# A change to a kernel

A Trainium2 kernel in raw Bass. Each change is traced through the code before it is run; then its result is given, and at the end why.

## The inputs

From the reference program:

~~~python
kernel_name = 'mk_gnn_preln_d2_gnn_r64_d02b62'
~~~

The reference program's inputs, by name, type and shape:

~~~text
x: float32 [50000, 128]
src: int32 [25000]
dst: int32 [25000]
edge_attr_128: float32 [25000, 128]
L0_gnn_W_pre: float32 [128, 256]
L0_gnn_b_pre: float32 [128]
L0_gnn_W_post: float32 [128, 1664]
L0_gnn_b_post: float32 [128]
L0_gnn_W_lin: float32 [128, 128]
L0_gnn_b_lin: float32 [128]
L1_gnn_W1: float32 [256, 256]
L1_gnn_b1: float32 [256]
L1_gnn_W2: float32 [256, 128]
L1_gnn_b2: float32 [128]
~~~

## The kernel

This version passes the check below. Parts that the changes do not touch are left out, as marked.

~~~python
import math
import concourse.bass as bass
from concourse import mybir
ALU = mybir.AluOpType
ACT = mybir.ActivationFunctionType
F32 = mybir.dt.float32
BF16 = mybir.dt.bfloat16
F32R = mybir.dt.float32r
I32 = mybir.dt.int32
P = 128
TILES = 4
CHUNK = P * TILES
LN_EPS = 1e-5
STD_EPS = 1e-5
# ... lines 15 to 17 left out
SCALERS = 3
MX, MN, ME, SD = range(AGGS)
def build(nc, x, src, dst, edge_attr, w_pre, b_pre, w_post, b_post, w_lin, b_lin, w1, b1, w2, b2, out):
    N, F = x.shape
    E = src.shape[0]
    HID = w1.shape[1]
    assert F == P and HID == 2 * P and N >= CHUNK and N < FAR
    NODE_CHUNKS = -(-N // CHUNK)
    EDGE_CHUNKS = -(-E // CHUNK)
    ROWS = 2 * EDGE_CHUNKS
# ... lines 28 to 31 left out
    LAST_EDGE_ROWS = E - (EDGE_CHUNKS - 1) * CHUNK
# ... lines 33 to 36 left out
    def sb(name, shape, dt=F32):
        return nc.alloc_sbuf_tensor(name, shape, dt)
    bank = [nc.alloc_psum_tensor(f"bank{i}", [P, CHUNK], F32) for i in range(8)]
    sems = {}
    def sem(name):
        if name not in sems:
            sems[name] = nc.alloc_semaphore(name)
        return sems[name]
    ident = sb("ident", [P, P])
    w_pre_sb = sb("w_pre_sb", [P, 2 * P])
    attr = sb("attr", [P, 4, TILES, P])
    w_post_sb = attr[:].rearrange("p s j f -> p (s j f)")[:, 0:13 * P]
# ... lines 49 to 54 stand in the diff
    w1_hi = sb("w1_hi", [P, 2, HID], F32R)
    w1_lo = sb("w1_lo", [P, 2, HID], F32R)
    w2_sb = sb("w2_sb", [P, 2, P])
    w1_attr = sb("w1_attr", [P, HID])
# ... lines 59 to 93 left out
    scale = sb("scale", [P, 2, ROWS, 2])
    nx1 = sb("nx1", [P, 2, TILES, P])
    nx1b = sb("nx1b", [P, 4, TILES, P])
# ... lines 97 to 103 stand in the diff
    nsd1 = sb("nsd1", [P, 2, TILES])
    nrs1 = sb("nrs1", [P, 2, TILES])
    nbn2 = sb("nbn2", [P, 2, TILES, 6])
    nmv2 = sb("nmv2", [P, 2, TILES, 2])
    nsd2 = sb("nsd2", [P, 2, TILES])
    nrs2 = sb("nrs2", [P, 2, TILES])
    nms2 = sb("nms2", [P, 2, TILES])
    xs = sb("xs", [P, 4, TILES, P])
    nx = xs
    xd = sb("xd", [P, 4, TILES, P])
    xdc = sb("xdc", [P, 4, TILES, P])
    nxc = xdc[:, 2:4]
    keep = sb("keep", [P, 4, CHUNK], BF16)
    reset = sb("reset", [P, 4, CHUNK], BF16)
    lift = sb("lift", [P, 4, CHUNK], BF16)
    inv = sb("inv", [P, 4, CHUNK])
    idx = sb("idx", [P, 4, 2, TILES], I32)
    stats_go = sb("stats_go", [P, 1])
    gather_go = sb("gather_go", [P, 1])
    oidx = sb("oidx", [P, 4, TILES], I32)
    amp_att = sb("amp_att", [P, 4, 2, TILES])
    bn1 = sb("bn1", [P, 2, 2 * TILES, 6])
# ... lines 126 to 138 stand in the diff
    run_min = sb("run_min", [P, 2, CHUNK])
    run_sum = sb("run_sum", [P, 2, CHUNK])
    run_sq = sb("run_sq", [P, 2, CHUNK])
    run_attr = sb("run_attr", [P, 2, CHUNK])
    mean_b = sb("mean_b", [P, CHUNK])
    mean_b2 = sb("mean_b2", [P, CHUNK])
    sq_mean = sb("sq_mean", [P, CHUNK])
    var = sb("var", [P, CHUNK])
    var_pos = sb("var_pos", [P, CHUNK])
    attr_mean = sb("attr_mean", [P, 2, CHUNK])
    part = sb("part", [P, 2, P])
    part2 = sb("part2", [P, 2, P])
    x1 = nx1
    x1b = nx1b
    bn2 = sb("bn2", [P, 2, TILES, 6])
# ... lines 154 to 158 left out
    h2t = nh2t
    h2l = nh2l
# ... lines 161 to 167 stand in the diff
    def run_passes(eng, node_step, edge_step):
        for k in range(N_LO, N_LOOP):
            node_step(k, 0)
        with eng.Fori(0, N_LOOPS) as i:
            for u in range(NU):
                node_step(N_LOOP + u, i)
        for k in range(N_LOOP + N_LOOPS * NU, N_HI):
            node_step(k, 0)
            if k - N_HI >= E_LO:
                edge_step(k - N_HI, 0)
# ... lines 178 to 184 left out
    def node(c):
        return 0 <= c < NODE_CHUNKS
    def edge(c):
        return 0 <= c < EDGE_CHUNKS
# ... lines 189 to 191 left out
    with nc.Block() as block:
        @block.sync
        def _(sp):
# ... lines 195 to 224 left out
            def node_step(k, i):
                c = k + 6
                if node(c):
                    if c >= 4:
# ... lines 229 to 235 stand in the diff
                        sp.wait_ge(sem(f"n_stored{(c - 1) % 2}"), 16 * ((c - 1) // 2 + 1))
                    sp.dma_start(node_rows(out, c, i), nout[:, c % 2]).then_inc(sem(f"n_stored{c % 2}"), 16)
            def edge_step(k, i):
                c = k + 4
                if edge(c):
# ... lines 241 to 247 left out
                    for dst_sb, row in ((keep, keep_row), (reset, reset_row), (lift, lift_row), (inv, inv_row)):
                        sp.dma_start(dst_sb[:, s, :],
                                     row[bass.ds(c * CHUNK + i * (EU * CHUNK), CHUNK)]
                                     .rearrange("(a w) -> a w", a=1).to_broadcast([P, CHUNK])).then_inc(m, 16)
                    a = sem(f"e_attr_in{s}")
                    if c < EDGE_CHUNKS - 1:
                        rows = edge_attr[bass.ds(c * CHUNK + i * (EU * CHUNK), CHUNK), :]
# ... lines 255 to 264 left out
        def _(pool):
            fixed = sem("ident_ready")
# ... lines 267 to 272 left out
            def node_step(k, i):
                c = k
                if node(c):
# ... lines 276 to 280 left out
                    pool.tensor_tensor(nx1b[:, c % 4], nx1[:, c % 2], b2_all[:], ALU.add).then_inc(sem("n_x1b"), 1)
                c = k + 2
                if node(c):
                    pool.wait_ge(sem(f"n_in{c % 4}"), 16 * (c // 4 + 1) + 16 * i)
# ... lines 285 to 290 stand in the diff
                    pool.wait_ge(sem("e_mixed"), TILES * (c + 1) + TILES * EU * i)
                    if c >= 4:
                        pool.wait_ge(sem("e_out"), c - 3 + EU * i)
                    if c == 0:
                        pool.wait_ge(sem("n_out"), NODE_CHUNKS)
                    pool.tensor_tensor(x1b[:, c % 4], x1[:, c % 2], b2_all[:], ALU.add).then_inc(sem("e_x1b"), 1)
                c = k + 2
                if edge(c):
                    pool.wait_ge(sem(f"e_gathered{c % 4}"), 16 * 2 * TILES * (c // 4 + 1) + 16 * 2 * TILES * i)
                    if c == 2:
                        pool.wait_ge(sem("n_x1"), NODE_CHUNKS)
                    if c >= 4:
                        pool.wait_ge(sem("e_mixed"), TILES * (c - 3) + TILES * EU * i)
                    pool.tensor_tensor(xdc[:, c % 4], xd[:, c % 4], edge_const[:], ALU.add).then_inc(sem("e_xdc"), 1)
                    t = bass.ds(2 * c + (2 * EU) * i, 2)
                    pool.tensor_copy(amp_att[:, c % 4].rearrange("p w (r h) -> p w r h", h=2), scale[:, :, t, :]).then_inc(sem("e_scale"), 1)
# ... lines 307 to 323 left out
                        pool.wait_ge(sem("n_norm1"), NODE_CHUNKS)
# ... lines 325 to 327 left out
                        pool.wait_ge(sem("e_norm1"), c - 3 + EU * i)
                        pool.wait_ge(sem("e_norm1d"), c - 3 + EU * i)
# ... lines 330 to 355 left out
                        pool.wait_ge(sem("e_u_psum"), 2 * (c - 1) + 2 * EU * i)
# ... lines 357 to 364 left out
        def _(pe):
# ... lines 366 to 370 left out
            pe.wait_ge(sem("weights_copied"), 1)
            for b in range(13):
                mm = pe.matmul(bank[1 + b // 4][:, b % 4 * P:(b % 4 + 1) * P], w_post_sb[:, b * P:(b + 1) * P], w_lin_t[:],
# ... lines 374 to 377 left out
            pe.wait_ge(sem("comb_copied"), 1)
            pe.wait_ge(sem("lone_std_ready"), 1)
            for s in range(SCALERS):
                mm = pe.matmul(bank[6][:, 0:P], lone_std[:, s, :], comb_agg[:, SD, s, :], start=(s == 0), stop=(s == SCALERS - 1))
# ... lines 382 to 394 left out
            def node_step(k, i):
                c = k + 1
                if node(c):
                    pe.wait_ge(sem("n_norm1"), c + 1 + NU * i)
                    if c >= 1:
                        pe.wait_ge(sem("n_ht"), c + NU * i)
                    for j in range(TILES):
                        mm = pe.transpose(bank[0][:, j * P:(j + 1) * P], nh[:, c % 2, j, :], ident[:])
                    mm.then_inc(sem("n_turn1"), 1)
                c = k - 1
                if node(c):
                    pe.wait_ge(sem("n_norm2"), c + 1 + NU * i)
                    if c >= 1:
                        pe.wait_ge(sem("n_h2l"), c + NU * i)
# ... lines 409 to 415 stand in the diff
                        pe.wait_ge(sem("n_out"), c + NU * i)
                    for j in range(TILES):
                        for m in range(2):
                            mm = pe.matmul(bank[5][:, j * P:(j + 1) * P], nut[:, c % 2, m, j * P:(j + 1) * P], w2_sb[:, m, :],
                                           start=(m == 0), stop=(m == 1))
                    mm.then_inc(sem("n_out_psum"), 1)
                c = k + 1
                if node(c):
# ... lines 424 to 426 left out
                    for j in range(TILES):
# ... lines 428 to 434 stand in the diff
                        if c >= 1:
                            pe.wait_ge(sem("n_ut"), 2 * c - 1 + m + 2 * NU * i)
# ... lines 437 to 443 stand in the diff
                    pe.wait_ge(sem("n_out"), NODE_CHUNKS)
                if c == 0 and j == 1:
                    pe.wait_ge(sem("n_ut"), 2 * NODE_CHUNKS)
                if j >= 2:
                    pe.wait_ge(sem("e_mixed"), TILES * c + j - 1 + TILES * EU * i)
                elif c >= 1:
                    pe.wait_ge(sem("e_mixed"), TILES * (c - 1) + j + 3 + TILES * EU * i)
                cols = slice(j * P, (j + 1) * P)
                for a in range(AGGS):
                    if j == 0:
                        pe.wait_ge(sem(f"e_agg{a}"), c + 1 + EU * i)
# ... lines 455 to 462 stand in the diff
                    pe.wait_ge(sem("e_norm1"), c + 1 + EU * i)
                    if c == 0:
                        pe.wait_ge(sem("n_ht"), NODE_CHUNKS)
                        pe.wait_ge(sem("n_x1"), NODE_CHUNKS)
                    if c >= 3:
                        pe.wait_ge(sem("e_h2l"), c - 2 + EU * i)
                    for j in range(TILES):
                        mm = pe.transpose(bank[0][:, j * P:(j + 1) * P], hs[:, c % 2, j, :], ident[:])
                    mm.then_inc(sem("e_turned_s"), 1)
                    pe.wait_ge(sem("e_norm1d"), c + 1 + EU * i)
                    if c >= 3:
                        pe.wait_ge(sem("e_ut"), 2 * (c - 2) + 2 * EU * i)
                    for j in range(TILES):
                        mm = pe.transpose(bank[1][:, j * P:(j + 1) * P], hd[:, c % 2, j, :], ident[:])
                    mm.then_inc(sem("e_turned_d"), 1)
                c = k
                if edge(c):
                    pe.wait_ge(sem(f"e_attr_in{c % 4}"),
                               16 * (c // 4 + 1) + 16 * i + (16 if c == EDGE_CHUNKS - 1 else 0))
                    if c == 0:
                        pe.wait_ge(sem("n_h2l"), NODE_CHUNKS)
                    if c >= 1:
                        pe.wait_ge(sem("e_attr_run"), c + EU * i)
                    for j in range(TILES):
                        mm = pe.transpose(bank[2][:, j * P:(j + 1) * P], attr[:, c % 4, j, :], ident[:])
                    mm.then_inc(sem("e_turned_attr"), 1)
                    layer0(c, 0, i)
                c = k + 1
                if edge(c):
# ... lines 492 to 495 left out
                    pe.matmul(bank[3][:], ws_t[:], hst[:, c % 2, :], start=True, stop=True).then_inc(sem("e_b_psum"), 1)
# ... lines 497 to 503 stand in the diff
                    if not edge(k + 1) and c >= 1:
                        pe.wait_ge(sem("e_h2l"), c + EU * i)
                    for j in range(TILES):
                        mm = pe.transpose(bank[0][:, j * P:(j + 1) * P], h2[:, c % 2, j, :], ident[:])
                    mm.then_inc(sem("e_turned2"), 1)
                c = k
                if edge(c):
# ... lines 511 to 517 stand in the diff
                    for m, b in ((0, 7), (1, 1)):
# ... lines 519 to 529 stand in the diff
                c = k - 1
                if edge(c):
                    pe.wait_ge(sem("e_ut"), 2 * (c + 1) + 2 * EU * i)
                    for j in range(TILES):
                        for m in range(2):
                            mm = pe.matmul(bank[7][:, j * P:(j + 1) * P], ut[:, c % 2, m, j * P:(j + 1) * P], w2_sb[:, m, :],
                                           start=(m == 0), stop=(m == 1))
                    mm.then_inc(sem("e_out_psum"), 1)
# ... lines 538 to 542 left out
        def _(act):
            act.wait_ge(sem("count_ready"), 1)
            act.activation(to_turn[0:ROWS, 3, :], count[0:ROWS, :], ACT.Ln, bias=1.0).then_inc(sem("amp_ready"), 1)
            act.wait_ge(sem("eps_ready"), 1)
            def node_step(k, i):
# ... lines 548 to 551 left out
                        act.wait_ge(sem("n_rs2"), c - 1 + NU * i)
# ... lines 553 to 555 left out
                    act.wait_ge(sem("n_turn1"), c + 1 + NU * i)
# ... lines 557 to 560 left out
                if node(c):
                    act.wait_ge(sem("n_turn2"), c + 1 + NU * i)
                    if c >= 2:
                        act.wait_ge(sem("n_u_psum"), 2 * (c - 1) + 2 * NU * i)
                    act.activation(nh2t[:, c % 2, :], bank[2][:], ACT.Relu).then_inc(sem("n_h2t"), 1)
                c = k + 3
                if node(c):
                    act.wait_ge(sem("n_mv1"), c + 1 + NU * i)
                    if c >= 2:
                        act.wait_ge(sem("n_rs1"), c - 1 + NU * i)
                    act.activation(nsd1[:, c % 2, :], nmv1[:, c % 2, :, 1], ACT.Sqrt, bias=eps_col[:]).then_inc(sem("n_sd1"), 1)
                c = k
                if node(c):
                    b = c % 2
                    act.wait_ge(sem("n_ms2"), c + 1 + NU * i)
                    if c >= 2:
                        act.wait_ge(sem("n_turn2"), c - 1 + NU * i)
                    for j in range(TILES):
# ... lines 579 to 585 stand in the diff
                        if c >= 2:
                            act.wait_ge(sem("n_out_psum"), c - 1 + NU * i)
                        act.activation(nut[:, c % 2, m, :], bank[6 + m][:], ACT.Relu, bias=b1_col[:, m:m + 1]).then_inc(sem("n_ut"), 1)
            def edge_step(k, i):
                c = k - 1
                if edge(c):
# ... lines 592 to 594 left out
                    act.activation(sd2[:, c % 2, :], mv2[:, c % 2, :, 1], ACT.Sqrt, bias=eps_col[:]).then_inc(sem("e_sd2"), 1)
                c = k + 1
                if edge(c):
                    act.wait_ge(sem("e_turned_s"), c + 1 + EU * i)
                    if c == 0:
                        act.wait_ge(sem("n_y_psum"), NODE_CHUNKS)
# ... lines 601 to 605 left out
                        act.wait_ge(sem("e_layer0"), TILES * (c - 1) + TILES * EU * i)
                    act.activation(hdt[:, c % 2, :], bank[1][:], ACT.Relu).then_inc(sem("e_hdt"), 1)
                c = k - 1
                if edge(c):
# ... lines 610 to 613 left out
                    for j in range(TILES):
                        last = act.activation(h2[:, b, j, :], x1[:, b, j, :], ACT.Identity,
                                              scale=rs2[:, b, j:j + 1], bias=ms2[:, b, j:j + 1])
                    last.then_inc(sem("e_norm2"), 1)
                c = k + 2
                if edge(c):
                    act.wait_ge(sem("e_mv1"), c + 1 + EU * i)
                    if c >= 2:
                        act.wait_ge(sem("e_rs1"), c - 1 + EU * i)
                    act.activation(sd1[:, c % 2, :], mv1[:, c % 2, :, 1], ACT.Sqrt, bias=eps_col[:]).then_inc(sem("e_sd1"), 1)
# ... lines 624 to 628 left out
                    act.activation(bsq[:, c % 2, :], bank[3][:], ACT.Square).then_inc(sem("e_bsq"), 1)
# ... lines 630 to 641 stand in the diff
                    if c >= 2:
                        act.wait_ge(sem("e_u_psum"), 2 * (c - 1) + 2 * EU * i)
                    act.activation(h2t[:, c % 2, :], bank[0][:], ACT.Relu).then_inc(sem("e_h2t"), 1)
                def hidden(m, b):
                    c = k - 1
                    act.wait_ge(sem("e_u_psum"), 2 * c + m + 1 + 2 * EU * i)
                    if c >= 2:
                        act.wait_ge(sem("e_out_psum"), c - 1 + EU * i)
                    act.activation(ut[:, c % 2, m, :], bank[b][:], ACT.Relu, bias=b1_col[:, m:m + 1]).then_inc(sem("e_ut"), 1)
# ... lines 651 to 668 left out
                        act.wait_ge(sem("e_layer0"), TILES * (c - 1) + TILES * EU * i)
# ... lines 670 to 672 left out
        def _(dve):
            chain = sem("dve_setup")
            done = [0]
            def after(ins):
                ins.then_inc(chain, 1)
                done[0] += 1
                dve.wait_ge(chain, done[0])
# ... lines 680 to 683 left out
            for s, v in enumerate((1.0, log2, 1.0 / log2)):
                last = dve.memset(lone_std[:, s, :], math.sqrt(STD_EPS) * v)
            last.then_inc(sem("lone_std_ready"), 1)
            dve.wait_ge(sem("weights_turned"), 1)
            dve.tensor_copy(w_lin_t[:], bank[0][:, 0:P])
            dve.tensor_copy(wd_t[:], bank[0][:, P:2 * P])
# ... lines 690 to 696 stand in the diff
            dve.tensor_copy(comb_x[:], bank[1][:, 0:P])
            for b in range(1, 13):
# ... lines 699 to 704 stand in the diff
                last.then_inc(sem("const_ready"), 1)
            dve.wait_ge(sem("const_ready"), TILES)
            dve.wait_ge(sem("const_psum"), 2)
            for j in range(TILES):
                last = dve.tensor_tensor(lone_const[:, j, :], bank[6][:, 0:P], edge_const[:, j, :], ALU.add)
                last.then_inc(sem("const_ready"), 1)
            R = slice(0, ROWS)
# ... lines 712 to 715 left out
            after(dve.tensor_copy(dst_f[R], dst_i[R]))
            dve.tensor_scalar(to_turn[R, 1, :], dst_f[R, 1:RW + 1], float(N - 1), None, ALU.min).then_inc(sem("to_turn_ready"), 1)
            dve.tensor_tensor(first[R], dst_f[R, 1:RW + 1], dst_f[R, 0:RW], ALU.not_equal)
            after(dve.tensor_tensor(final[R], dst_f[R, 1:RW + 1], dst_f[R, 2:RW + 2], ALU.not_equal))
            dve.tensor_scalar(keep_sb[R], first[R], -1.0, 1.0, ALU.mult, ALU.add)
            dve.tensor_scalar(reset_sb[R], first[R], RESET, None, ALU.mult)
            dve.tensor_scalar(lift_sb[R], first[R], -RESET, None, ALU.mult)
# ... lines 723 to 736 left out
            dve.scalar_tensor_tensor(count[R], pos1[R], 1.0, seg_start[R], ALU.add, ALU.subtract).then_inc(sem("count_ready"), 1)
            dve.wait_ge(sem("count_ready"), 1)
            dve.reciprocal(inv_count[R], count[R]).then_inc(sem("masks_done"), 1)
            dve.wait_ge(sem("amp_ready"), 1)
            dve.reciprocal(to_turn[R, 4, :], to_turn[R, 3, :]).then_inc(sem("to_turn_ready"), 2)
            for n in range(5):
                for h in range(2):
                    dve.wait_ge(sem("turned"), 2 * n + h + 1)
                    to = index[:, n, :, h] if n < 3 else scale[:, n - 3, :, h]
                    dve.tensor_copy(to, bank[h][:, 0:ROWS]).then_inc(sem("turned_out"), 1)
            def node_step(k, i):
                if node(k + 3):
                    c, b, s = k + 3, (k + 3) % 2, (k + 3) % 4
                    dve.wait_ge(sem(f"n_in{s}"), 16 * (c // 4 + 1) + 16 * i)
                    for j in range(TILES):
                        last = dve.bn_stats(nbn1[:, b, j, :], nx[:, s, j, :])
                    last.then_inc(sem("n_bn1"), 1)
                    dve.wait_ge(sem("n_bn1"), c + 1 + NU * i)
# ... lines 755 to 763 stand in the diff
                if node(k):
                    c, b = k, k % 2
                    dve.wait_ge(sem("n_sd2"), c + 1 + NU * i)
# ... lines 767 to 799 stand in the diff
                        dve.wait_ge(sem(f"n_stored{b}"), 16 * (c // 2) + 8 * NU * i)
                    dve.tensor_tensor(nout[:, b], bank[5][:].rearrange("p (j f) -> p j f", j=TILES), nx1b[:, c % 4],
                                      ALU.add).then_inc(sem("n_out"), 1)
                if node(k + 1):
# ... lines 804 to 809 left out
                    dve.tensor_tensor(nx1[:, b], bank[1][:].rearrange("p (j f) -> p j f", j=TILES), nxc[:, b],
                                      ALU.add).then_inc(sem("n_x1"), 1)
                    dve.wait_ge(sem("n_x1"), c + 1 + NU * i)
                    for j in range(TILES):
                        last = dve.bn_stats(nbn2[:, b, j, :], nx1[:, b, j, :])
                    last.then_inc(sem("n_bn2"), 1)
                    dve.wait_ge(sem("n_bn2"), c + 1 + NU * i)
                    dve.memset(stats_go[:], 0.0)
# ... lines 818 to 842 stand in the diff
                    for n, rows in ((0, xs), (1, xd)):
                        for j in range(TILES):
# ... lines 845 to 851 stand in the diff
                        dve.wait_ge(sem("e_norm2"), c - 1 + EU * i)
                    dve.reciprocal(rs2[:, b, :], sd2[:, b, :]).then_inc(sem("e_rs2"), 1)
                    dve.wait_ge(sem("e_rs2"), c + 1 + EU * i)
                    dve.scalar_tensor_tensor(ms2[:, b, :], mv2[:, b, :, 0], -1.0, rs2[:, b, :],
                                             ALU.mult, ALU.mult).then_inc(sem("e_ms2"), 1)
                if edge(k + 2):
                    b = k % 2
# ... lines 859 to 885 stand in the diff
                        dve.wait_ge(sem("e_attr_run"), c + EU * i)
                    if c >= 2:
                        dve.wait_ge(sem("e_attr_mean"), c - 1 + EU * i)
# ... lines 889 to 940 stand in the diff
                    dve.scalar_tensor_tensor(agg[:, b, ME, :], bank[4][:], b_pre_col[:], mean_b[:],
                                             ALU.add, ALU.add).then_inc(sem(f"e_agg{ME}"), 1)
# ... lines 943 to 945 left out
                        dve.wait_ge(sem("e_var_pos"), c + EU * i)
# ... lines 947 to 961 stand in the diff
                    if c == 0:
                        for n in range(2):
                            dve.wait_ge(sem(f"n_stored{n}"), 16 * ((NODE_CHUNKS - n + 1) // 2))
                    if c >= 2:
# ... lines 966 to 973 stand in the diff
            run_passes(dve, node_step, edge_step)
# ... lines 975 to 990 left out
~~~

## The check

Each version is built for the chip and then run in the instruction-level simulator with its race detector on. The run must end, and the outputs must be finite and agree with the reference within bounds. A version can fail by a data race, a semaphore race, a deadlock, NaN or inf, wrong values, a read of memory that it has not written, or a refusal by the build. The simulator fills memory that was never written with NaN and refuses most reads of bytes that still belong to an earlier tile.

## Change 1, to the kernel above

~~~diff
--- before.py
+++ after.py
@@ -49,6 +49,10 @@
     w_lin_sb = sb("w_lin_sb", [P, P])
     w_lin_t = sb("w_lin_t", [P, P])
     wd_t = sb("wd_t", [P, P])
+    wd_hi = sb("wd_hi", [P, P], F32R)
+    wd_lo = sb("wd_lo", [P, P], F32R)
+    comb_x_hi = sb("comb_x_hi", [P, P], F32R)
+    comb_x_lo = sb("comb_x_lo", [P, P], F32R)
     ws_t = sb("ws_t", [P, P])
     comb_x = sb("comb_x", [P, P])
     comb_agg = sb("comb_agg", [P, AGGS, SCALERS, P])
@@ -97,7 +101,7 @@
     nh2 = sb("nh2", [P, 2, TILES, P])
     nh2t = sb("nh2t", [P, 2, CHUNK], F32R)
     nut = sb("nut", [P, 2, 2, CHUNK])
-    nh2l = sb("nh2l", [P, CHUNK], F32R)
+    nh2l = sb("nh2l", [P, 2, CHUNK], F32R)
     nout = sb("nout", [P, 2, TILES, P])
     nbn1 = sb("nbn1", [P, 2, TILES, 6])
     nmv1 = sb("nmv1", [P, 2, TILES, 2])
@@ -126,13 +130,14 @@
     mv1 = sb("mv1", [P, 2, 2 * TILES, 2])
     sd1 = sb("sd1", [P, 2, 2 * TILES])
     rs1 = sb("rs1", [P, 2, 2 * TILES])
-    ms1 = sb("ms1", [P, 2, TILES])
+    ms1 = sb("ms1", [P, 2, 2 * TILES])
     hs = sb("hs", [P, 2, TILES, P])
     nh = hs
     hd = sb("hd", [P, 2, TILES, P])
     hst = sb("hst", [P, 2, CHUNK])
     nht = hst
-    hdt = sb("hdt", [P, 2, CHUNK])
+    hdt = sb("hdt", [P, 2, CHUNK], F32R)
+    hdl = sb("hdl", [P, 2, CHUNK], F32R)
     bsq = sb("bsq", [P, 2, CHUNK])
     run_max = sb("run_max", [P, 2, CHUNK])
     w1_sb = run_max[:].rearrange("p b (k h) -> p (b k) h", h=HID)[:, 0:2, :]
@@ -161,7 +166,7 @@
     ut = nut
     eout = nout
     NU, EU = 4, 4
-    N_LO, N_HI, N_LOOP = -6, NODE_CHUNKS + 2, 6
+    N_LO, N_HI, N_LOOP = -6, NODE_CHUNKS + 3, 6
     N_LOOPS = (NODE_CHUNKS - 7 - N_LOOP) // NU
     E_LO, E_HI, E_LOOP = -4, EDGE_CHUNKS + 2, 4
     E_LOOPS = (EDGE_CHUNKS - 5 - E_LOOP) // EU
@@ -229,7 +234,7 @@
                         sp.wait_ge(sem("n_norm1"), c - 3 + NU * i)
                         sp.wait_ge(sem("n_xc"), c - 3 + NU * i)
                     sp.dma_start(nx[:, c % 4], node_rows(x, c, i)).then_inc(sem(f"n_in{c % 4}"), 16)
-                c = k - 2
+                c = k - 3
                 if node(c):
                     sp.wait_ge(sem("n_out"), c + 1 + NU * i)
                     if c == NODE_CHUNKS - 1:
@@ -285,6 +290,14 @@
                     if c >= 2:
                         pool.wait_ge(sem("n_x1"), c - 1 + NU * i)
                     pool.tensor_tensor(nxc[:, c % 2], nx[:, c % 4], lone_const[:], ALU.add).then_inc(sem("n_xc"), 1)
+                    pool.wait_ge(fixed, 1)
+                    pool.wait_ge(sem("n_rs1"), c + 1 + NU * i)
+                    if c >= 2:
+                        pool.wait_ge(sem("n_turn1"), c - 1 + NU * i)
+                    for j in range(TILES):
+                        last = pool.tensor_scalar(nh[:, c % 2, j, :], nx[:, c % 4, j, :], nmv1[:, c % 2, j, 0:1],
+                                                  nrs1[:, c % 2, j:j + 1], ALU.subtract, ALU.mult)
+                    last.then_inc(sem("n_norm1"), 1)
             def edge_step(k, i):
                 c = k - 1
                 if edge(c):
@@ -409,7 +422,7 @@
                     for j in range(TILES):
                         mm = pe.transpose(bank[2][:, j * P:(j + 1) * P], nh2[:, c % 2, j, :], ident[:])
                     mm.then_inc(sem("n_turn2"), 1)
-                c = k - 2
+                c = k - 3
                 if node(c):
                     pe.wait_ge(sem("n_ut"), 2 * (c + 1) + 2 * NU * i)
                     if c >= 1:
@@ -428,7 +441,7 @@
                         mm = pe.matmul(bank[1][:, j * P:(j + 1) * P], nht[:, c % 2, j * P:(j + 1) * P], comb_x[:],
                                        start=True, stop=True)
                     mm.then_inc(sem("n_y_psum"), 1)
-                c = k - 1
+                c = k - 2
                 if node(c):
                     pe.wait_ge(sem("n_h2l"), c + 1 + NU * i)
                     for m in range(2):
@@ -437,7 +450,7 @@
                         cols = slice(m * P, (m + 1) * P)
                         pe.matmul(bank[6 + m][:], w1_lo[:, 0, cols], nh2t[:, c % 2, :], start=True, stop=False)
                         pe.matmul(bank[6 + m][:], w1_hi[:, 0, cols], nh2t[:, c % 2, :], start=False, stop=False)
-                        pe.matmul(bank[6 + m][:], w1_hi[:, 0, cols], nh2l[:], start=False, stop=True).then_inc(sem("n_u_psum"), 1)
+                        pe.matmul(bank[6 + m][:], w1_hi[:, 0, cols], nh2l[:, c % 2, :], start=False, stop=True).then_inc(sem("n_u_psum"), 1)
             def layer0(c, j, i):
                 acc = bank[5 + j % 2]
                 if c == 0 and j == 0:
@@ -455,8 +468,10 @@
                     pe.matmul(acc[:, 0:SCALERS * P], agg[:, c % 2, a, cols],
                               comb_agg[:, a].rearrange("p s f -> p (s f)"), start=(a == 0), stop=False,
                               skip_group_check=True)
-                pe.matmul(acc[:, 0:P], hdt[:, c % 2, cols], comb_x[:], start=False, stop=True,
-                          skip_group_check=True).then_inc(sem("e_layer0"), 1)
+                for h, w in ((hdt, comb_x_lo), (hdl, comb_x_hi), (hdt, comb_x_hi)):
+                    mm = pe.matmul(acc[:, 0:P], h[:, c % 2, cols], w[:], start=False, stop=(w is comb_x_hi and h is hdt),
+                                   skip_group_check=True)
+                mm.then_inc(sem("e_layer0"), 1)
             def edge_step(k, i):
                 c = k + 1
                 if edge(c):
@@ -497,7 +512,10 @@
                     pe.wait_ge(sem("e_hdt"), c + 1 + EU * i)
                     if c >= 1:
                         pe.wait_ge(sem(f"e_agg{ME}"), c + EU * i)
-                    pe.matmul(bank[4][:], wd_t[:], hdt[:, c % 2, :], start=True, stop=True).then_inc(sem("e_a_psum"), 1)
+                    pe.matmul(bank[4][:], wd_lo[:], hdt[:, c % 2, :], start=True, stop=False)
+                    pe.matmul(bank[4][:], wd_hi[:], hdt[:, c % 2, :], start=False, stop=False)
+                    pe.wait_ge(sem("e_hdl"), c + 1 + EU * i)
+                    pe.matmul(bank[4][:], wd_hi[:], hdl[:, c % 2, :], start=False, stop=True).then_inc(sem("e_a_psum"), 1)
                 c = k - 1
                 if edge(c):
                     pe.wait_ge(sem("e_norm2"), c + 1 + EU * i)
@@ -511,7 +529,7 @@
                     layer0(c, 1, i)
                 c = k - 1
                 if edge(c):
-                    pe.wait_ge(sem("e_h2l"), c + 1 + EU * i)
+                    pe.wait_ge(sem("e_h2t"), c + 1 + EU * i)
                     pe.wait_ge(sem("e_attr_mean"), c + 1 + EU * i)
                     if c >= 1:
                         pe.wait_ge(sem("e_out"), c + EU * i)
@@ -519,11 +537,13 @@
                         if c >= 1:
                             pe.wait_ge(sem("e_ut"), 2 * c - 1 + m + 2 * EU * i)
                         cols = slice(m * P, (m + 1) * P)
-                        pe.matmul(bank[b][:], w1_lo[:, 0, cols], h2t[:, c % 2, :], start=True, stop=False)
+                        pe.matmul(bank[b][:], w1_attr[:, cols], attr_mean[:, c % 2, :], start=True, stop=False)
+                        pe.matmul(bank[b][:], w1_lo[:, 0, cols], h2t[:, c % 2, :], start=False, stop=False)
                         pe.matmul(bank[b][:], w1_hi[:, 0, cols], h2t[:, c % 2, :], start=False, stop=False)
-                        pe.matmul(bank[b][:], w1_hi[:, 0, cols], h2l[:], start=False, stop=False)
-                        pe.matmul(bank[b][:], w1_attr[:, cols], attr_mean[:, c % 2, :],
-                                  start=False, stop=True).then_inc(sem("e_u_psum"), 1)
+                        if m == 0:
+                            pe.wait_ge(sem("e_h2l"), c + 1 + EU * i)
+                        pe.matmul(bank[b][:], w1_hi[:, 0, cols], h2l[:, c % 2, :], start=False,
+                                  stop=True).then_inc(sem("e_u_psum"), 1)
                 c = k
                 if edge(c):
                     layer0(c, 2, i)
@@ -579,7 +599,7 @@
                         last = act.activation(nh2[:, b, j, :], nx1[:, b, j, :], ACT.Identity,
                                               scale=nrs2[:, b, j:j + 1], bias=nms2[:, b, j:j + 1])
                     last.then_inc(sem("n_norm2"), 1)
-                c = k - 1
+                c = k - 2
                 if node(c):
                     for m in range(2):
                         act.wait_ge(sem("n_u_psum"), 2 * c + m + 1 + 2 * NU * i)
@@ -630,12 +650,16 @@
                 c = k + 2
                 if edge(c):
                     act.wait_ge(sem("e_ms1"), c + 1 + EU * i)
+                    if c == 0:
+                        act.wait_ge(sem("n_turn1"), NODE_CHUNKS)
                     if c >= 2:
                         act.wait_ge(sem("e_turned_d"), c - 1 + EU * i)
-                    for j in range(TILES):
-                        last = act.activation(hd[:, c % 2, j, :], xd[:, c % 4, j, :], ACT.Identity,
-                                              scale=rs1[:, c % 2, TILES + j:TILES + j + 1], bias=ms1[:, c % 2, j:j + 1])
-                    last.then_inc(sem("e_norm1d"), 1)
+                    for n, h, rows in ((0, hs, xs), (1, hd, xd)):
+                        for j in range(TILES):
+                            t = n * TILES + j
+                            last = act.activation(h[:, c % 2, j, :], rows[:, c % 4, j, :], ACT.Identity,
+                                                  scale=rs1[:, c % 2, t:t + 1], bias=ms1[:, c % 2, t:t + 1])
+                        last.then_inc(sem("e_norm1" if n == 0 else "e_norm1d"), 1)
                 c = k - 1
                 if edge(c):
                     act.wait_ge(sem("e_turned2"), c + 1 + EU * i)
@@ -690,7 +714,9 @@
             dve.tensor_copy(ws_t[:], bank[0][:, 2 * P:3 * P]).then_inc(sem("weights_copied"), 1)
             dve.wait_ge(sem("weights_in"), 16 * 13)
             dve.tensor_copy(w1_attr[:], w1_sb[:, 1, :])
+            dve.tensor_copy(wd_hi[:], wd_t[:])
             after(dve.tensor_copy(w1_hi[:], w1_sb))
+            dve.tensor_tensor(wd_lo[:], wd_t[:], wd_hi[:], ALU.subtract)
             dve.tensor_tensor(w1_lo[:], w1_sb, w1_hi[:], ALU.subtract).then_inc(sem("w1_split"), 1)
             dve.tensor_copy(b_post_wide[:], b_post_col[:].to_broadcast([P, P])).then_inc(sem("b_post_ready"), 1)
             dve.wait_ge(sem("comb_ready"), 1)
@@ -699,6 +725,8 @@
                 s, a = (b - 1) // AGGS, (b - 1) % AGGS
                 last = dve.tensor_copy(comb_agg[:, a, s, :], bank[1 + b // 4][:, b % 4 * P:(b % 4 + 1) * P])
             last.then_inc(sem("comb_copied"), 1)
+            after(dve.tensor_copy(comb_x_hi[:], comb_x[:]))
+            dve.tensor_tensor(comb_x_lo[:], comb_x[:], comb_x_hi[:], ALU.subtract)
             dve.wait_ge(sem("const_psum"), 1)
             for j in range(TILES):
                 last = dve.tensor_tensor(edge_const[:, j, :], bank[5][:, 0:P], b_lin_all[:], ALU.add)
@@ -755,9 +783,14 @@
                 if node(k + 2):
                     c, b = k + 2, k % 2
                     dve.wait_ge(sem("n_sd1"), c + 1 + NU * i)
+                    if c >= 2:
+                        dve.wait_ge(sem("n_norm1"), c - 1 + NU * i)
                     dve.reciprocal(nrs1[:, b, :], nsd1[:, b, :]).then_inc(sem("n_rs1"), 1)
                 if node(k + 3):
                     c, b = k + 3, (k + 3) % 2
+                    if c >= 2:
+                        dve.wait_ge(sem("n_norm1"), c - 1 + NU * i)
+                        dve.memset(stats_go[:], 0.0)
                     for j in range(TILES):
                         last = dve.bn_aggr(nmv1[:, b, j, :], nbn1[:, b, j, :])
                     last.then_inc(sem("n_mv1"), 1)
@@ -767,33 +800,20 @@
                     if c >= 2:
                         dve.wait_ge(sem("n_norm2"), c - 1 + NU * i)
                     dve.reciprocal(nrs2[:, b, :], nsd2[:, b, :]).then_inc(sem("n_rs2"), 1)
-                if node(k + 2):
-                    c, b, s = k + 2, k % 2, (k + 2) % 4
-                    dve.wait_ge(sem("n_rs1"), c + 1 + NU * i)
-                    if c >= 2:
-                        dve.wait_ge(sem("n_turn1"), c - 1 + NU * i)
-                    for j in range(TILES):
-                        last = dve.tensor_scalar(nh[:, b, j, :], nx[:, s, j, :], nmv1[:, b, j, 0:1], nrs1[:, b, j:j + 1],
-                                                 ALU.subtract, ALU.mult)
-                        if j == 0 and node(k):
-                            dve.wait_ge(sem("n_rs2"), k + 1 + NU * i)
-                            dve.scalar_tensor_tensor(nms2[:, b, :], nmv2[:, b, :, 0], -1.0, nrs2[:, b, :],
-                                                     ALU.mult, ALU.mult).then_inc(sem("n_ms2"), 1)
-                    last.then_inc(sem("n_norm1"), 1)
-                elif node(k):
+                if node(k):
                     b = k % 2
-                    dve.wait_ge(sem("n_rs2"), k + 1)
+                    dve.wait_ge(sem("n_rs2"), k + 1 + NU * i)
                     dve.scalar_tensor_tensor(nms2[:, b, :], nmv2[:, b, :, 0], -1.0, nrs2[:, b, :],
                                              ALU.mult, ALU.mult).then_inc(sem("n_ms2"), 1)
                 if node(k - 1):
                     c = k - 1
                     dve.wait_ge(sem("n_h2t"), c + 1 + NU * i)
-                    if c >= 1:
-                        dve.wait_ge(sem("n_u_psum"), 2 * c + 2 * NU * i)
-                    dve.scalar_tensor_tensor(nh2l[:], bank[2][:], 0.0, nh2t[:, c % 2, :],
+                    if c >= 2:
+                        dve.wait_ge(sem("n_u_psum"), 2 * (c - 1) + 2 * NU * i)
+                    dve.scalar_tensor_tensor(nh2l[:, c % 2, :], bank[2][:], 0.0, nh2t[:, c % 2, :],
                                              ALU.max, ALU.subtract).then_inc(sem("n_h2l"), 1)
-                if node(k - 2):
-                    c, b = k - 2, k % 2
+                if node(k - 3):
+                    c, b = k - 3, (k - 3) % 2
                     dve.wait_ge(sem("n_out_psum"), c + 1 + NU * i)
                     dve.wait_ge(sem("n_x1b"), c + 1 + NU * i)
                     if c >= 2:
@@ -818,25 +838,28 @@
                     for j in range(TILES):
                         last = dve.bn_aggr(nmv2[:, b, j, :], nbn2[:, b, j, :])
                     last.then_inc(sem("n_mv2"), 1)
-            def mix(c, j, i):
-                b = c % 2
+            def mix_amp(c, j, i):
                 acc = bank[5 + j % 2]
                 dve.wait_ge(sem("e_layer0"), TILES * c + j + 1 + TILES * EU * i)
                 if j == 0:
                     dve.wait_ge(sem("e_xdc"), c + 1 + EU * i)
                     dve.wait_ge(sem("e_scale"), c + 1 + EU * i)
-                    if c >= 2:
-                        dve.wait_ge(sem("e_x1b"), c - 1 + EU * i)
-                        dve.wait_ge(sem("e_norm2"), c - 1 + EU * i)
-                dve.scalar_tensor_tensor(part[:, j % 2, :], acc[:, P:2 * P], amp_att[:, c % 4, 0, j:j + 1], xdc[:, c % 4, j, :],
-                                         ALU.mult, ALU.add).then_inc(sem("e_part"), 1)
+                dve.scalar_tensor_tensor(part[:, j % 2, :], acc[:, P:2 * P], amp_att[:, c % 4, 0, j:j + 1],
+                                         xdc[:, c % 4, j, :], ALU.mult, ALU.add).then_inc(sem("e_part"), 1)
+            def mix_att(c, j, i):
+                acc = bank[5 + j % 2]
                 dve.wait_ge(sem("e_part"), TILES * c + j + 1 + TILES * EU * i)
-                dve.scalar_tensor_tensor(part2[:, j % 2, :], acc[:, 2 * P:3 * P], amp_att[:, c % 4, 1, j:j + 1], part[:, j % 2, :],
-                                         ALU.mult, ALU.add).then_inc(sem("e_part2"), 1)
+                dve.scalar_tensor_tensor(part2[:, j % 2, :], acc[:, 2 * P:3 * P], amp_att[:, c % 4, 1, j:j + 1],
+                                         part[:, j % 2, :], ALU.mult, ALU.add).then_inc(sem("e_part2"), 1)
+            def mix_plain(c, j, i):
+                acc = bank[5 + j % 2]
                 dve.wait_ge(sem("e_part2"), TILES * c + j + 1 + TILES * EU * i)
-                ins = dve.tensor_tensor(x1[:, b, j, :], acc[:, 0:P], part2[:, j % 2, :], ALU.add)
-                ins.then_inc(sem("e_mixed"), 1)
+                if j == 0 and c >= 2:
+                    dve.wait_ge(sem("e_x1b"), c - 1 + EU * i)
+                    dve.wait_ge(sem("e_norm2"), c - 1 + EU * i)
+                dve.tensor_tensor(x1[:, c % 2, j, :], acc[:, 0:P], part2[:, j % 2, :], ALU.add).then_inc(sem("e_mixed"), 1)
             def edge_step(k, i):
+                have, ahead, behind = edge(k), edge(k + 1), edge(k - 1)
                 if edge(k + 2):
                     c, b, s = k + 2, k % 2, (k + 2) % 4
                     dve.wait_ge(sem(f"e_gathered{s}"), 16 * 2 * TILES * (c // 4 + 1) + 16 * 2 * TILES * i)
@@ -845,7 +868,7 @@
                             last = dve.bn_stats(bn1[:, b, n * TILES + j, :], rows[:, s, j, :])
                     last.then_inc(sem("e_bn1"), 1)
                     dve.wait_ge(sem("e_bn1"), c + 1 + EU * i)
-                if edge(k - 1):
+                if behind:
                     c, b = k - 1, (k - 1) % 2
                     dve.wait_ge(sem("e_sd2"), c + 1 + EU * i)
                     if c >= 2:
@@ -859,27 +882,13 @@
                     for j in range(2 * TILES):
                         last = dve.bn_aggr(mv1[:, b, j, :], bn1[:, b, j, :])
                     last.then_inc(sem("e_mv1"), 1)
-                c = k + 2
-                if edge(c):
-                    b, s = c % 2, c % 4
-                    dve.wait_ge(sem("e_sd1"), c + 1 + EU * i)
-                    if c >= 2:
-                        dve.wait_ge(sem("e_norm1d"), c - 1 + EU * i)
-                    dve.reciprocal(rs1[:, b, :], sd1[:, b, :]).then_inc(sem("e_rs1"), 1)
-                    dve.wait_ge(sem("e_rs1"), c + 1 + EU * i)
-                    dve.scalar_tensor_tensor(ms1[:, b, :], mv1[:, b, TILES:, 0], -1.0, rs1[:, b, TILES:],
-                                             ALU.mult, ALU.mult).then_inc(sem("e_ms1"), 1)
-                    if c == 0:
-                        dve.wait_ge(sem("n_turn1"), NODE_CHUNKS)
-                    if c >= 2:
-                        dve.wait_ge(sem("e_turned_s"), c - 1 + EU * i)
-                    for j in range(TILES):
-                        last = dve.tensor_scalar(hs[:, b, j, :], xs[:, s, j, :], mv1[:, b, j, 0:1], rs1[:, b, j:j + 1],
-                                                 ALU.subtract, ALU.mult)
-                    last.then_inc(sem("e_norm1"), 1)
-                c = k
-                if edge(c):
-                    b, s = c % 2, c % 4
+                if ahead:
+                    c, b = k + 1, (k + 1) % 2
+                    dve.wait_ge(sem("e_hdt"), c + 1 + EU * i)
+                    dve.scalar_tensor_tensor(hdl[:, b, :], bank[1][:], 0.0, hdt[:, b, :],
+                                             ALU.max, ALU.subtract).then_inc(sem("e_hdl"), 1)
+                if have:
+                    c, b, s = k, k % 2, k % 4
                     dve.wait_ge(sem(f"e_masks_in{s}"), 64 * (c // 4 + 1) + 64 * i)
                     dve.wait_ge(sem("e_turned_attr"), c + 1 + EU * i)
                     if c >= 1:
@@ -889,52 +898,66 @@
                     before = run_attr[:, 1 - b, CHUNK - 1:CHUNK] if c else 0.0
                     dve.tensor_tensor_scan(run_attr[:, b, :], keep[:, s, :], bank[2][:], before,
                                            ALU.mult, ALU.add).then_inc(sem("e_attr_run"), 1)
-                c = k + 1
-                if edge(c):
-                    b, s = c % 2, c % 4
+                    mix_amp(c, 0, i)
+                if edge(k + 2):
+                    c, b = k + 2, k % 2
+                    dve.wait_ge(sem("e_sd1"), c + 1 + EU * i)
+                    if c >= 2:
+                        dve.wait_ge(sem("e_norm1d"), c - 1 + EU * i)
+                    dve.reciprocal(rs1[:, b, :], sd1[:, b, :]).then_inc(sem("e_rs1"), 1)
+                if have:
+                    mix_att(k, 0, i)
+                if edge(k + 2):
+                    dve.wait_ge(sem("e_rs1"), c + 1 + EU * i)
+                    dve.scalar_tensor_tensor(ms1[:, b, :], mv1[:, b, :, 0], -1.0, rs1[:, b, :],
+                                             ALU.mult, ALU.mult).then_inc(sem("e_ms1"), 1)
+                if have:
+                    mix_plain(k, 0, i)
+                c, b, s = k + 1, (k + 1) % 2, (k + 1) % 4
+                end = slice(CHUNK - 1, CHUNK)
+                if ahead:
                     dve.wait_ge(sem("e_bsq"), c + 1 + EU * i)
                     dve.wait_ge(sem(f"e_masks_in{s}"), 64 * (c // 4 + 1) + 64 * i)
                     if c:
                         dve.wait_ge(sem("e_sqsum"), c + EU * i)
-                    end = slice(CHUNK - 1, CHUNK)
                     dve.tensor_tensor_scan(run_max[:, b, :], reset[:, s, :], bank[3][:],
                                            run_max[:, 1 - b, end] if c else 0.0, ALU.add, ALU.max).then_inc(sem("e_max"), 1)
                     dve.tensor_tensor_scan(run_min[:, b, :], lift[:, s, :], bank[3][:],
                                            run_min[:, 1 - b, end] if c else 0.0, ALU.add, ALU.min).then_inc(sem("e_min"), 1)
-                if edge(k - 1):
-                    c = k - 1
-                    dve.wait_ge(sem("e_h2t"), c + 1 + EU * i)
-                    if c >= 1:
-                        dve.wait_ge(sem("e_u_psum"), 2 * c + 2 * EU * i)
-                    dve.scalar_tensor_tensor(h2l[:], bank[0][:], 0.0, h2t[:, c % 2, :],
-                                             ALU.max, ALU.subtract).then_inc(sem("e_h2l"), 1)
-                c = k + 1
-                if edge(k):
-                    mix(k, 0, i)
-                if edge(c):
                     dve.tensor_tensor_scan(run_sum[:, b, :], keep[:, s, :], bank[3][:],
                                            run_sum[:, 1 - b, end] if c else 0.0, ALU.mult, ALU.add).then_inc(sem("e_sum"), 1)
+                if behind:
+                    p = k - 1
+                    dve.wait_ge(sem("e_h2t"), p + 1 + EU * i)
+                    if p >= 2:
+                        dve.wait_ge(sem("e_u_psum"), 2 * (p - 1) + 2 * EU * i)
+                    dve.scalar_tensor_tensor(h2l[:, p % 2, :], bank[0][:], 0.0, h2t[:, p % 2, :],
+                                             ALU.max, ALU.subtract).then_inc(sem("e_h2l"), 1)
+                if ahead:
                     dve.tensor_tensor_scan(run_sq[:, b, :], keep[:, s, :], bsq[:, b, :],
                                            run_sq[:, 1 - b, end] if c else 0.0, ALU.mult, ALU.add).then_inc(sem("e_sqsum"), 1)
-                if edge(k):
-                    mix(k, 1, i)
-                if edge(c):
-                    dve.wait_ge(sem("e_a_psum"), c + 1 + EU * i)
                     dve.wait_ge(sem("e_sum"), c + 1 + EU * i)
-                    dve.wait_ge(sem("e_max"), c + 1 + EU * i)
-                    dve.wait_ge(sem("e_min"), c + 1 + EU * i)
-                    if c >= 2:
-                        dve.wait_ge(sem("e_layer0"), TILES * (c - 1) + TILES * EU * i)
                     if c >= 1:
                         dve.wait_ge(sem("e_mean_b2"), c + EU * i)
                     dve.tensor_tensor(mean_b[:], run_sum[:, b, :], inv[:, s, :], ALU.mult).then_inc(sem("e_mean_b"), 1)
+                if have:
+                    mix_amp(k, 1, i)
+                if ahead:
+                    dve.wait_ge(sem("e_a_psum"), c + 1 + EU * i)
+                    dve.wait_ge(sem("e_max"), c + 1 + EU * i)
+                    if c >= 2:
+                        dve.wait_ge(sem("e_layer0"), TILES * (c - 1) + TILES * EU * i)
                     dve.scalar_tensor_tensor(agg[:, b, MX, :], bank[4][:], b_pre_col[:], run_max[:, b, :],
                                              ALU.add, ALU.add).then_inc(sem(f"e_agg{MX}"), 1)
+                if have:
+                    mix_att(k, 1, i)
+                if ahead:
+                    dve.wait_ge(sem("e_min"), c + 1 + EU * i)
                     dve.scalar_tensor_tensor(agg[:, b, MN, :], bank[4][:], b_pre_col[:], run_min[:, b, :],
                                              ALU.add, ALU.add).then_inc(sem(f"e_agg{MN}"), 1)
-                if edge(k):
-                    mix(k, 2, i)
-                if edge(c):
+                if have:
+                    mix_plain(k, 1, i)
+                if ahead:
                     dve.wait_ge(sem("e_sqsum"), c + 1 + EU * i)
                     dve.tensor_tensor(sq_mean[:], run_sq[:, b, :], inv[:, s, :], ALU.mult).then_inc(sem("e_sq_mean"), 1)
                     dve.wait_ge(sem("e_mean_b"), c + 1 + EU * i)
@@ -947,15 +970,11 @@
                     dve.tensor_tensor(var[:], sq_mean[:], mean_b2[:], ALU.subtract).then_inc(sem("e_var"), 1)
                     dve.wait_ge(sem("e_var"), c + 1 + EU * i)
                     dve.wait_ge(sem(f"e_agg{ME}"), c + 1 + EU * i)
-                if edge(k):
-                    c, b = k, k % 2
-                    mix(c, 3, i)
-                    dve.wait_ge(sem("e_mixed"), TILES * (c + 1) + TILES * EU * i)
-                    for j in range(TILES):
-                        last = dve.bn_stats(bn2[:, b, j, :], x1[:, b, j, :])
-                    last.then_inc(sem("e_bn2"), 1)
-                    dve.wait_ge(sem("e_bn2"), c + 1 + EU * i)
-                if edge(k - 1):
+                if have:
+                    mix_amp(k, 2, i)
+                    mix_att(k, 2, i)
+                    mix_plain(k, 2, i)
+                if behind:
                     c, b = k - 1, (k - 1) % 2
                     dve.wait_ge(sem("e_out_psum"), c + 1 + EU * i)
                     dve.wait_ge(sem("e_x1b"), c + 1 + EU * i)
@@ -966,8 +985,17 @@
                         dve.wait_ge(sem(f"e_scattered{(c - 2) % 4}"), 16 * TILES * ((c - 2) // 4 + 1) + 16 * TILES * i)
                     dve.tensor_tensor(eout[:, b], bank[7][:].rearrange("p (j f) -> p j f", j=TILES), x1b[:, c % 4],
                                       ALU.add).then_inc(sem("e_out"), 1)
-                if edge(k):
-                    b = k % 2
+                if have:
+                    c, b = k, k % 2
+                    mix_amp(c, 3, i)
+                    mix_att(c, 3, i)
+                    mix_plain(c, 3, i)
+                    dve.wait_ge(sem("e_mixed"), TILES * (c + 1) + TILES * EU * i)
+                    for j in range(TILES):
+                        last = dve.bn_stats(bn2[:, b, j, :], x1[:, b, j, :])
+                    last.then_inc(sem("e_bn2"), 1)
+                    dve.wait_ge(sem("e_bn2"), c + 1 + EU * i)
+                    dve.memset(stats_go[:], 0.0)
                     for j in range(TILES):
                         last = dve.bn_aggr(mv2[:, b, j, :], bn2[:, b, j, :])
                     last.then_inc(sem("e_mv2"), 1)
~~~

### Trace

1. The diff, in order.
- New F32R buffers `wd_hi/wd_lo/comb_x_hi/comb_x_lo`; `nh2l` (alias `h2l`) gets two slots; `ms1` doubles; `hdt` becomes F32R; new `hdl`.
- `N_HI` becomes `NODE_CHUNKS + 3`. Node store, out matmul and out add move to k-3; node hidden layer (banks 6, 7) moves to k-2.
- Pool takes over node norm1 (`nh`, `n_norm1`).
- PE splits the `comb_x`, `wd_t` and u matmuls (banks 5/6, 4, 7/1); new sem `e_hdl`.
- ACT takes over edge `hs` (`e_norm1`).
- DVE: setup splits of `wd_t` and `comb_x`; node waits changed; `mix` cut into three; edge order rearranged; `hdl` read from bank 1.

2. Node pipeline at a middle step k. DVE `nrs1`(k+2) waits `n_sd1`, made by ACT at step k-1 from `n_mv1`(k+2), DVE step k-1. Pool at step k then meets `n_rs1 >= c + 1`. DVE's new wait before `bn_aggr(nmv1)` for c=k+3 is `n_norm1 >= c - 1`, so chunk k+1, pool step k-1. No cycle. The same count guards `nrs1`: chunk c-2, which used the slot, has been read by Pool.

3. Is the Pool `tensor_scalar` legal? Both pointers are fp32 `[P, 1]` in SBUF, as are the input and output. `nh` slot reuse waits `n_turn1 >= c - 1`, which means chunk c-2 was transposed. `pool.wait_ge(fixed, 1)` refers to increments in lines left out; nothing printed condemns it.

4. Node tail. u(k-2) needs `n_h2l`(k-2), DVE step k-1; ut(k-2) follows on ACT in step k; out(k-3) needs ut(k-3), ACT step k-1. `nh2l[:, c % 2]` is overwritten after `n_u_psum >= 2 * (c - 1)`, so chunk c-2 is consumed. `nh2t` is overwritten by ACT under that same count, and that u matmul itself waited `n_h2l`, so DVE's read of `nh2t` is ordered too. `nut` slot: ACT waits `n_out_psum >= c - 1`, chunk c-2, PE one step earlier.

5. Does the shift break guards inside the hardware loop? Base k is 6..9, so base c for the moved out block is 3..6. Its guards are `c >= 1` and `c >= 2`, both true. `nx1b` has four slots: out(c) is at DVE step c+3, ahead of x1(c+4) in that step, and Pool's x1b(c+4) needs x1(c+4). Last trip: out(NODE_CHUNKS-1) is at k = NODE_CHUNKS+2 = N_HI-1, inside the range.

6. Node to edge. Edge steps -4..-1 run with node steps NODE_CHUNKS-1..NODE_CHUNKS+2. ACT writes `hs` for chunk 0 at edge step -2 after `n_turn1 >= NODE_CHUNKS`, reached at PE node step NODE_CHUNKS-2. `h2l` for p=0 follows `e_h2t`, from a PE transpose issued after every node matmul; matmuls complete in program order. Clean.

7. Edge norm1 on ACT. The removed DVE wait on `e_turned_s` is replaced by `e_turned_d >= c - 1`; turned_d(c-2) comes after turned_s(c-2) on PE, so both `hs` and `hd` slots are free. `rs1` waits `e_norm1d >= c - 1`, whose ACT instruction follows the `hs` reads. `ms1` covers eight columns and `mv1[:, b, :, 0]` has eight.

8. Bank 1 at edge step k: turned_d(k+1), ACT `hdt`, DVE `hdl` after `e_hdt`, then u(k-1) for m=1. Can u overwrite it before `hdl` has read it? PE waits `e_hdl >= c + 1` before the last a matmul, earlier in the same step, so no. The next turned_d(k+2) waits `e_ut >= 2k`, both halves through chunk k-1. The `hdl` slot of chunk k-1 was last read by layer0(k-1, 3), whose `e_layer0` DVE waited for in step k-1.

9. Cycle check of edge step k. DVE: ms2(k-1), mv1(k+2), hdl(k+1), amp(k,0), rs1, ms1, plain(k,0), scans, h2l(k-1). PE's layer0(k,0) comes before b(k+1); a(k+1) needs `hdl`, already done; turned2(k-1) needs norm2, enabled by ms2. ACT h2t(k-1) sits after `hs/hd`(k+2), which need ms1, before h2l on DVE. u(k-1) needs h2l, given before mix_amp(k,2) waits for layer0(k,2). layer0(k,2) needs `e_mixed` 4k+1, given by plain(k,0). No cycle on the printed lines.

10. u accumulation: `start=True` moved to the attr matmul, `stop=True` to the `h2l` one; four products remain. The a and layer0 splits are lo·h, hi·h, hi·l with one start per group. Values hold. The new `hdt`/`hdl` operands are F32R on both sides and are written as F32R.

11. DVE scans and aggregates: mean_b waits `e_sum`, MX waits `e_max` and `e_a_psum`, MN waits `e_min`. Bank 4 order MX, MN, ME is unchanged. In the `edge(k + 2)` pieces, c and b stay k+2 and k%2, since mix functions have their own locals.

12. Setup on DVE. `dve.tensor_copy(comb_x[:], bank[1][:, 0:P])` writes `comb_x` with no increment. Twelve `comb_agg` copies follow and the last does `then_inc(sem("comb_copied"), 1)`, on which DVE never waits here. Next comes the added `after(dve.tensor_copy(comb_x_hi[:], comb_x[:]))`, which reads `comb_x`. The `after` waits only once that read has been issued. Is the read ordered behind the write? The previous DVE wait is `comb_ready`, before the write, so no semaphore orders the pair. The Trainium skill's Vector engine page says the drain does not make a same-engine read-after-write safe, and that a semaphore or one intervening DVE op removed the stale read in measurement. Twelve ops intervene, so silicon would likely read good data, but a checker that orders accesses by semaphores has nothing to pair them with.

13. The same shape in `dve.tensor_copy(wd_hi[:], wd_t[:])`. `wd_t` is written just before the `ws_t` copy that increments `weights_copied`; DVE then waits only `weights_in`, a DMA semaphore whose issue is in lines left out. No printed wait covers `wd_t`. `wd_lo` and `comb_x_lo` are fine: each follows an `after` on a later or the same instruction.

14. Elsewhere DVE waits on its own semaphores for such pairs: `wait_ge(sem("count_ready"), 1)` before `reciprocal`, `const_ready` before `lone_const`, `e_part` before `part2`. That fits a detector that demands a wait, though the distance of twelve ops leaves room for it to be accepted.

15. Weighing. Growth is about 8 KiB per partition and the total cannot be formed. The pipeline changes close. What remains are the unsynchronised reads of `wd_t` and `comb_x` by the added setup copies, present on every schedule and met before the main loops. The likelier result is a data race report there; a pass follows if the detector takes in-order DVE work at that distance as ordered.

Verdict before the run: it fails with a data race (chance of passing: 45 in 100).

### Result

The version failed with a data race.

~~~text
RaceCondition: Single-core race (core 0)
READ(wd_t) without proper synchronization with prior op WRITE(wd_t) which is DVE instruction #8, but this READ is only synchronized with DVE instructions through #0.
Prior Instruction I-4734 : DVE TensorCopy out=[dt.float32@wd_t_set:[[128, 128], [1, 128]]] in=[dt.float32@bank0_set+128:[[512, 128], [1, 128]]] 
Current Instruction I-4738 : DVE TensorCopy out=[dt.float32r@wd_hi_set:[[128, 128], [1, 128]]] in=[dt.float32@wd_t_set:[[128, 128], [1, 128]]] 
~~~

## Trying a fix

Steps 12 and 13 found this fault. The message's prior `I-4734`, DVE #8, writes `wd_t`; current `I-4738` reads it into `wd_hi`, synchronized only through #0. Waits on `weights_copied` and, for the twin read of `comb_x`, `comb_copied` count increments that follow those writes.

~~~diff
--- before.py
+++ after.py
@@ -715,4 +715,5 @@
             dve.wait_ge(sem("weights_in"), 16 * 13)
             dve.tensor_copy(w1_attr[:], w1_sb[:, 1, :])
+            dve.wait_ge(sem("weights_copied"), 1)
             dve.tensor_copy(wd_hi[:], wd_t[:])
             after(dve.tensor_copy(w1_hi[:], w1_sb))
@@ -726,4 +727,5 @@
                 last = dve.tensor_copy(comb_agg[:, a, s, :], bank[1 + b // 4][:, b % 4 * P:(b % 4 + 1) * P])
             last.then_inc(sem("comb_copied"), 1)
+            dve.wait_ge(sem("comb_copied"), 1)
             after(dve.tensor_copy(comb_x_hi[:], comb_x[:]))
             dve.tensor_tensor(comb_x_lo[:], comb_x[:], comb_x_hi[:], ALU.subtract)
~~~

Each wait names an increment that DVE itself issued just before it and after the write in question, so neither can deadlock and both reads become ordered. `wd_lo` and `comb_x_lo` already follow an `after`. No space and no increment is added. The remaining risk is a second fault in the rearranged pipeline, hidden because the first report came in setup; the printed slot guards appear closed, but some lines are left out. Chance of passing: 82 in 100.

The patched version passed the check.

The run confirms that the two waits together clear the reported race and that no second fault shows; neither wait was run alone, and it was not run on a chip. Both supply real order, so the patch cures the fault. It gives up no part of the change, only DVE's freedom to issue each setup read before the awaited copy completes. The forecast's "just before it" fails for `weights_copied`: the `weights_in` wait and `w1_attr` copy stand between.

## Why change 1 failed

The deciding rule, borne out by the message, is that DVE program order alone does not synchronise this read with the earlier write: it needs an explicit drain, or a wait that counts an increment raised by the write or by a later DVE compute instruction, or one from another engine that had itself waited for such an increment. Before the change the printed readers of `wd_t` and `comb_x` were PE matmuls, and PE waits on `weights_copied` and `comb_copied`.

On a chip, the `ws_t` and `w1_attr` copies stand between write and read. The Trainium skill's Vector engine page measured that one intervening DVE op removes the stale read, so likely only the checker objects, though this kernel was not run on a chip.

The trace in hindsight. The verdict before the run was right. Step 13 decided it, and step 12 found the same shape in `comb_x`, which the patched version also orders. Step 1 is wrong in one detail: the u matmuls are not newly split, since they had four products before the change and are only reordered, as step 10 has it. The doubt in steps 14 and 15, whether distance on one in-order engine might be accepted, is settled for `wd_t`, where two copies intervene; the twelve `comb_agg` copies were not tested without a wait. The passing run bears out step 9: the rearranged pipeline does not deadlock. Step 3 rests on left-out lines about `ident_ready`, and step 13 on the left-out issue of `weights_in`.

To carry over. When an added DVE instruction reads a buffer that an earlier DVE instruction wrote, look, after the write and before the read, for an explicit drain or for a DVE wait whose count needs an increment by that write or by a later DVE compute instruction, directly or through another engine that waited for it. An increment meant for another engine, or an `after` on the reader itself, does not supply it.
